# A change to a kernel

A Trainium2 kernel in raw Bass. Each change is traced through the code before it is run; then its result is given, and at the end why.

## The inputs

From the reference program:

~~~python
kernel_name = 'mk_flamingo_gated_d4_seqx_r8_309f21'
~~~

The reference program's inputs, by name, type and shape:

~~~text
x: float32 [2, 512, 128]
ctx_1024: float32 [2, 77, 128]
mask_Bx1xSxS2_if1: int32 [2, 1, 512, 77]
g_xattn: float32 [4]
g_ffn: float32 [4]
L0_xattn_w_sim: float32 [384]
L0_xattn_b_sim: float32 [1]
L0_xattn_W_qv: float32 [512, 128]
L0_xattn_b_qv: float32 [128]
L0_ffn_w1_shared: float32 [128, 512]
L0_ffn_w2_shared: float32 [512, 128]
L0_ffn_w1_routed: float32 [8, 128, 512]
L0_ffn_w2_routed: float32 [8, 512, 128]
L0_ffn_w_router: float32 [128, 8]
L1_xattn_Wq: float32 [128, 1024]
L1_xattn_Wk: float32 [128, 1024]
L1_xattn_Wv: float32 [128, 1024]
L1_xattn_Wo: float32 [1024, 128]
L1_ffn_w1: float32 [512, 128]
L1_ffn_b1: float32 [512]
L1_ffn_w2: float32 [128, 512]
L1_ffn_b2: float32 [128]
L2_xattn_Wq: float32 [128, 128]
L2_xattn_Wk: float32 [128, 128]
L2_xattn_Wv: float32 [128, 128]
L2_xattn_Wo: float32 [128, 128]
L2_xattn_bo: float32 [128]
L2_ffn_w_gate: float32 [512, 128]
L2_ffn_w_up: float32 [512, 128]
L2_ffn_w_down: float32 [128, 512]
L3_xattn_Wq: float32 [128, 128]
L3_xattn_bq: float32 [128]
L3_xattn_Wk: float32 [128, 128]
L3_xattn_bk: float32 [128]
L3_xattn_Wv: float32 [128, 128]
L3_xattn_bv: float32 [128]
L3_ffn_Wr: float32 [128, 8]
L3_ffn_br: float32 [8]
L3_ffn_W1: float32 [8, 128, 512]
L3_ffn_b1: float32 [8, 512]
L3_ffn_W2: float32 [8, 512, 128]
L3_ffn_b2: float32 [8, 128]
~~~

## The kernel

This version passes the check below. Parts that the changes do not touch are left out, as marked.

~~~python
from contextlib import ExitStack
import numpy as np
import concourse.bass as bass
from concourse import mybir
ALU = mybir.AluOpType
ACT = mybir.ActivationFunctionType
F32 = mybir.dt.float32
BF16 = mybir.dt.bfloat16
F32R = mybir.dt.float32r
I32 = mybir.dt.int32
U32 = mybir.dt.uint32
AX = mybir.AxisListType.X
P = 128
B, SEQ, D = 2, 512, 128
TB = SEQ // P
T = B * TB
R = 77
E = 8
FF = 512
C = FF // P
H = 16
HR = H * R
CH = -(-HR // P)
HB = 512 // R
HEADS = [(h, min(h + HB, H)) for h in range(0, H, HB)]
# ... lines 26 to 33 left out
PAIRS = 3
HALVES = [(h, min(h + 3, half + H // 2)) for half in (0, H // 2) for h in range(half, half + H // 2, 3)]
TCH = [(c, min(c + 4, CH)) for c in range(0, CH, 4)]
# ... lines 37 to 39 left out
EPS = 1e-5
# ... lines 41 to 44 left out
RAW = {"L1x": DH1, "L2x": DH2}
LAYERS = ["L0x", "L0f", "L1x", "L1f", "L2x", "L2f", "L3x", "L3f"]
class Ring:
# ... lines 48 to 51 left out
    def bank(self, key):
        return self.banks[self.use[key][0]]
    def full(self, key):
        return self.full_sems[self.use[key][0]]
    def free(self, key):
        return self.free_sems[self.use[key][0]]
# ... lines 58 to 61 left out
    def filled(self, key):
        return self.full(key), self.use[key][1] + 1
    def freed(self, key):
        return self.free(key), self.use[key][1] + 1
def bank_keys():
# ... lines 67 to 76 left out
    t += [("lnT", "L0f", b) for b in range(B)]
    s += [("router", 0), ("m1", 0), ("m1", PAIRS), ("router", 1), "rank"]
# ... lines 79 to 85 stand in the diff
        if j % 2 == 0 and j // 2 + 1 < len(GRP):
            t.append(("xgT", j // 2 + 1))
        if j < PAIRS:
# ... lines 89 to 93 left out
        elif j < PAIRS + B * len(TCH) + C + TB:
            o.append(("shy", 0, j - PAIRS - B * len(TCH) - C))
        if j >= 2:
# ... lines 97 to 118 stand in the diff
            s += [("maxT", 1), ("all", 1)]
            o += [("L1f", b) for b in range(B)]
    t += [("xqT", "L2f", 0), ("guT", 0), ("guT", 1), ("xqT", "L2f", 1)]
# ... lines 122 to 131 left out
def program(nc, a, out):
    ctx = ExitStack()
    with ctx:
        def sb(name, shape, dt=F32):
            return ctx.enter_context(nc.sbuf_tensor(name, shape, dt))
        def sem(name):
            return ctx.enter_context(nc.semaphore(name))
# ... lines 139 to 146 left out
        bo2 = sb("bo2", [P, D])
# ... lines 148 to 157 left out
        w2x = sb("w2x", [P, 4, D])
# ... lines 159 to 162 left out
        wr3 = sb("wr3", [P, E])
        br3 = sb("br3", [1, E])
# ... lines 165 to 172 stand in the diff
        before = sb("before", [P, P], BF16)
        onesb = sb("onesb", [P, P], BF16)
# ... lines 175 to 177 left out
        G = sb("G", [P, 8])
        minus_half = sb("minus_half", [P, TB])
# ... lines 180 to 184 left out
        k2blk = sb("k2blk", [P, B, H, R])
        v2 = sb("v2", [P, B, CH, D])
        k3T = sb("k3T", [P, B * R])
        m3 = sb("m3", [P, B * R])
        cb3 = sb("cb3_row", [1, B * R])
        v3 = sb("v3", [R, B, D])
# ... lines 191 to 198 left out
        bn = sb("bn", [P, T, 6])
        mv = sb("mv", [P, T, 2])
        rstd = sb("rstd", [P, T])
        less_means = sb("less_means", [P, T])
        shift = sb("shift", [P, T])
        var = sb("var", [P, B, TB])
        ln = sb("ln", [P, T, D])
        lnT = sb("lnT", [P, T, P])
        lnTf = lnT[:, :, :].rearrange("p t n -> p (t n)")
# ... lines 208 to 213 left out
        hqT, prodT = hq_prod[:, 0, :, :], hq_prod[:, 1, :, :]
# ... lines 215 to 240 left out
        xqT = sb("xqT", [P, T * P], BF16)
        hmax = sb("hmax", [P, B * C + 2])
# ... lines 243 to 251 left out
        pr = sb("pr", [P, 3, HR])
# ... lines 253 to 255 left out
        silu = pr[:, :, 0:FF]
        hqb = wkv1[:, :, :].rearrange("p w n -> p (w n)").bitcast(BF16).rearrange("p (c n) -> p c n", c=C)
        guT = hqb[:, :, :].rearrange("p c n -> p (c n)").rearrange("p (t c k) -> p t c k", t=T, c=C)
# ... lines 259 to 265 stand in the diff
        ctxTf = ctxT[:, :, :].rearrange("p b r -> p (b r)")
# ... lines 267 to 273 left out
        gy = ex_flat[:, 0:K2 * T * D].rearrange("p (k t d) -> p k t d", k=K2, t=T)
# ... lines 275 to 286 left out
        v2T = [wkv1[:, :, :].rearrange("p w n -> p (w n)")[:, 0:HR],
# ... lines 288 to 296 left out
        S = ring("S", banks[0:4], s_keys)
        TR = ring("T", banks[4:6], t_keys)
        O = ring("O", banks[6:8], o_keys)
# ... lines 300 to 311 left out
        v2T_ready = sem("v2T_ready")
# ... lines 313 to 321 left out
        combined = sem("combined")
# ... lines 323 to 329 left out
        ln_ready = sem("ln_ready")
        var_ready = sem("var_ready")
        rstd_ready = sem("rstd_ready")
# ... lines 333 to 343 left out
        pT_used = sem("pT_used")
        amax_ready = sem("amax_ready")
# ... lines 346 to 353 left out
        gq_ready = sem("gq_ready")
# ... lines 355 to 360 stand in the diff
        biased = sem("biased")
        stored = sem("stored")
        def ln_done(layer, b):
            if layer in LATE:
                return late_ln_ready, 2 * LATE.index(layer) + b + 1
            return ln_ready, 2 * LAYERS.index(layer) + b + 1
        def var_done(layer, b):
            return var_ready, 2 * LAYERS.index(layer) + b + 1
# ... lines 369 to 374 stand in the diff
            return pT_used, g + 1 - g // TB
        block = ctx.enter_context(nc.Block())
        @block.sync
        def _(sp):
            def ld(name, dst, src):
                sp.dma_start(dst, src).then_inc(ld_sem[name], 16)
# ... lines 381 to 447 left out
        def _(pool):
# ... lines 449 to 472 left out
            pool.affine_select(out=headmask[:, :], in_=headmask[:, :], compare_op=ALU.is_ge, fill=0.0,
# ... lines 474 to 480 stand in the diff
            pool.wait_ge(pool_step, 5)
            pool.affine_select(out=before[:, :], in_=onesb[:, :], compare_op=ALU.is_ge, fill=0.0,
                               base=-1, pattern=[[1, P]], channel_multiplier=-1).then_inc(const_ready, 1)
            def inverse_root(layer, first=0, last=B):
                for b in range(first, last):
                    pool.wait_ge(*var_done(layer, b))
                    pool.tensor_tensor(rstd[:, b * TB:b * TB + TB], var[:, b, :], minus_half[:, :],
                                       ALU.pow).then_inc(rstd_ready, 1)
            def root_and_shift(layer, b):
                ts = slice(b * TB, b * TB + TB)
                inverse_root(layer, b, b + 1)
                pool.wait_ge(rstd_ready, var_done(layer, b)[1])
                pool.tensor_tensor(shift[:, ts], less_means[:, ts], rstd[:, ts], ALU.mult).then_inc(shift_ready, 1)
            inverse_root("L0x")
            def add_bias(layer, bias, gate):
                first = (B + 1) * (layer == "L2x")
# ... lines 497 to 499 left out
                pool.wait_ge(biased, first + 1)
                for b in range(B):
                    rows = x[:, b * TB:b * TB + TB, :]
# ... lines 503 to 509 stand in the diff
                    pool.tensor_tensor(v, v, psums[:, n % 4, 1, :].unsqueeze(2).to_broadcast([P, H, R]),
                                       ALU.mult).then_inc(p_ready, 1)
# ... lines 512 to 525 left out
            for j in range(NB):
# ... lines 527 to 529 left out
                pool.indirect_dma_start(out=yt, out_offset=bass.IndirectOffsetOnAxis(ap=back[:, j:j + 1], axis=0),
                                        in_=ysb[:, j % 4, :], in_offset=None).then_inc(y_stored[j % 4], 16)
# ... lines 532 to 540 stand in the diff
            add_bias("L2x", bo2, 2)
            normalise("L2x", 2, T)
            inverse_root("L2f")
# ... lines 544 to 555 left out
        def _(act):
            def copy_out(ring_, key, dst, src):
                act.wait_ge(*ring_.filled(key))
                act.activation(dst, src, ACT.Copy).then_inc(ring_.free(key), 1)
            def copy_chunks(key, dst, c0, c1):
                bank = TR.bank(key)
                act.wait_ge(*TR.filled(key))
                full = min(c1, HR // P)
                ins = act.activation(dst[:, c0:full, :],
                                     bank[:, 0:(full - c0) * P].rearrange("p (c k) -> p c k", k=P), ACT.Copy)
                if full < c1:
                    ins = act.activation(dst[0:HR - full * P, full, :],
                                         bank[0:HR - full * P, (full - c0) * P:(full - c0 + 1) * P], ACT.Copy)
                ins.then_inc(TR.free(key), 1)
            def transposed(layer, b):
                copy_out(TR, ("lnT", layer, b), lnTf[:, b * SEQ:b * SEQ + SEQ], TR.bank(("lnT", layer, b))[:, :])
# ... lines 572 to 578 left out
            act.activation(G[:, :], gates[:, :], ACT.Tanh).then_inc(gates_ready, 1)
# ... lines 580 to 596 left out
            copy_out(S, "cw1", cw1[:, :, :], S.bank("cw1")[0:R, 0:B * D].rearrange("r (b d) -> r b d", b=B))
            probabilities(1)
            act.wait_ge(*S.freed(("all", "bat")))
# ... lines 600 to 610 stand in the diff
                                     accum_out=wq1_less[:, c:c + 1])
            ins.then_inc(wq1_ready, 1)
            act.wait_ge(wq1_ready, 1)
# ... lines 614 to 619 stand in the diff
            transposed("L0f", 1)
            act.wait_ge(gap_ready, 1)
            act.activation(tw[:, 1, :], tw[:, 0, :], ACT.Exp).then_inc(gap_exp, 1)
# ... lines 623 to 638 stand in the diff
                act.activation(hT[:, b, c, :], S.bank(key)[:, :], ACT.Silu).then_inc(S.free(key), 1)
# ... lines 640 to 645 left out
            for j in range(NB):
# ... lines 647 to 650 left out
                act.activation(hb[:, j % 3, :, :], S.bank(key)[:, :].rearrange("p (c k) -> p c k", c=C),
                               ACT.Silu).then_inc(S.free(key), 1)
# ... lines 653 to 656 left out
                elif j < PAIRS + B * len(TCH):
                    bb, i = divmod(j - PAIRS, len(TCH))
                    copy_chunks(("n1", bb, i), n1[:, bb, :, :], *TCH[i])
                elif j < PAIRS + B * len(TCH) + C:
                    shared_silu(0, j - PAIRS - B * len(TCH))
# ... lines 662 to 667 stand in the diff
            for k in range(K2):
# ... lines 669 to 695 stand in the diff
                    for i, (c0, c1) in enumerate(TCH):
                        if i == len(TCH) - 1 and n + 2 < T:
                            exps(n + 2)
# ... lines 699 to 701 left out
                    if layer == "L2x" and n == TB:
                        copy_out(O, ("L2x", 0), o2T[:, 0, :], O.bank(("L2x", 0))[:, :])
                if layer == "L2x":
# ... lines 705 to 710 stand in the diff
            for b in range(B):
                quantised("L1f", b)
            act.wait_ge(s1_ready, 1)
            for b in range(B):
                for c in range(C):
                    key = ("h1", b, c)
                    act.wait_ge(*S.filled(key))
                    act.activation(hT[:, b, c, :], S.bank(key)[:, :], ACT.Gelu, bias=wsc[:, 4 + c:5 + c],
                                   scale=wsc[:, 2:3]).then_inc(S.free(key), 1)
            load_table(4, ACT.Exp)
            act.wait_ge(h_scale, 1)
            act.activation(hT[:, 1, :, :], hT[:, 1, :, :], ACT.Identity, bias=magic[:, :],
                           scale=wsc[:, 10:11]).then_inc(h_rounded, 1)
            attention("L2x", (5, ACT.Silu))
            def gate_silu(n):
# ... lines 726 to 729 left out
                act.activation(silu[:, n % 2, :], S.bank(("gate", n))[:, :], ACT.Silu,
                               scale=tsc[:, 2, n:n + 1]).then_inc(S.free(("gate", n)), 1)
# ... lines 732 to 750 left out
            def late_rows(layer, b):
                act.wait_ge(shift_ready, 2 * LATE.index(layer) + b + 1)
                for n in range(b * TB, b * TB + TB):
                    ins = act.activation(ln[:, n, :], x[:, n, :], ACT.Identity, bias=shift[:, n:n + 1],
                                         scale=rstd[:, n:n + 1])
# ... lines 756 to 765 left out
            act.activation(guf[:, m % 4, :], guf[:, m % 4, :], ACT.Identity, bias=magic[:, :],
                           scale=tsc[:, 5, m:m + 1]).then_inc(last_rounded, 1)
# ... lines 768 to 775 left out
            def summed(b):
                key = ("lnT", "L3f", b)
                act.wait_ge(*TR.filled(key))
                act.activation(lnTf[:, b * SEQ:b * SEQ + SEQ], TR.bank(key)[:, :], ACT.Copy,
                               accum_out=sum3[:, b:b + 1]).then_inc(TR.free(key), 1)
            def relu(b, c):
                act.wait_ge(pick_ready, b + 1)
                key = ("h3", b, c)
                act.wait_ge(*S.filled(key))
                act.activation(hT[:, b, c, :], S.bank(key)[:, :], ACT.Relu,
# ... lines 786 to 796 stand in the diff
        @block.tensor
        def _(pe):
            def acquire(ring_, key):
                if ring_.reused(key):
                    pe.wait_ge(*ring_.freed_before(key))
                return ring_.bank(key)
            def transpose_rows(layer, b):
                key = ("lnT", layer, b)
                rows = x if layer in RAW else ln
                bank = acquire(TR, key)
                pe.wait_ge(*ln_done(layer, b))
                for t in range(TB):
                    ins = pe.transpose(bank[:, t * P:t * P + P], rows[:, b * TB + t, 0:D], ident[:, :])
                ins.then_inc(TR.full(key), 1)
            def columns_up(name, cols):
                bank = acquire(S, ("maxT", name))
                n = cols.shape[1]
                pe.transpose(bank[0:n, 0:P], cols, ident[:, :]).then_inc(S.full(("maxT", name)), 1)
# ... lines 815 to 826 left out
            def transpose_chunks(key, src, c0, c1, id_):
                bank = acquire(TR, key)
                for c in range(c0, c1):
                    n = min(P, HR - c * P)
                    ins = pe.transpose(bank[0:n, (c - c0) * P:(c - c0 + 1) * P], src[:, c * P:c * P + n], id_[:, :])
                ins.then_inc(TR.full(key), 1)
# ... lines 833 to 843 left out
            def idle_work(bank, n):
                for _ in range(n):
                    pe.matmul(bank[:, :].rearrange("p (c k) -> p c k", c=C), identb[:, :],
                              onesb[:, :].unsqueeze(1).to_broadcast([P, C, P]), start=True, stop=True)
# ... lines 848 to 924 left out
            def m3_and_v3():
                bank = acquire(S, "m3")
                pe.wait_ge(*S.freed("k3"))
                pe.matmul(bank[:, 0:B * R], w3x[:, 0, :], k3T[:, :], start=True, stop=True)
                pe.matmul(bank[0:1, B * R:2 * B * R], b3x[:, 0:1], k3T[:, :], start=True, stop=True).then_inc(S.full("m3"), 1)
                bank = acquire(S, "v3")
                for b in range(B):
                    pe.matmul(bank[0:R, b * D:b * D + D], ctxT[:, b, :], w3x[:, 2, :], start=True, stop=False)
                    ins = pe.matmul(bank[0:R, b * D:b * D + D], ones[0:1, 0:R], row_bv3[:, :], start=False, stop=True)
                ins.then_inc(S.full("v3"), 1)
# ... lines 935 to 972 left out
            pe.matmul(S.bank(("all", "w"))[:, 2:5], ones[:, :], wstat[:, 2:5],
                      start=True, stop=True).then_inc(S.full(("all", "w")), 1)
# ... lines 975 to 986 stand in the diff
                          start=True, stop=True).then_inc(S.full(("sh", b, c)), 1)
            def shared_down_part(t):
                bank = acquire(O, ("shy", 0, t))
# ... lines 990 to 993 left out
                ins.then_inc(O.full(("shy", 0, t)), 1)
            def shared_down(b):
# ... lines 996 to 1001 left out
                ins.then_inc(O.full(("shy", b)), 1)
# ... lines 1003 to 1025 left out
            for j in range(NB):
# ... lines 1027 to 1031 left out
                elif j < PAIRS + B * len(TCH):
                    bb, i = divmod(j - PAIRS, len(TCH))
                    pe.wait_ge(*S.freed(("n1T", len(HALVES) - 1)))
# ... lines 1035 to 1041 left out
            block_down(NB - 2)
            block_down(NB - 1)
# ... lines 1044 to 1072 stand in the diff
                        for c in range(CH):
                            k = min(P, HR - c * P)
                            ins = pe.matmul(o, prT[0:k, n % 2, c, :], n1[0:k, n // TB, c, :],
                                            start=(c == 0), stop=(c == CH - 1))
                    else:
                        for i in range(max(len(cs) for cs in QCH)):
                            for q, cs in enumerate(QCH):
                                if i < len(cs):
                                    c = cs[i]
# ... lines 1082 to 1088 stand in the diff
                    for t in range(TB):
# ... lines 1090 to 1119 stand in the diff
                    for i, (c0, c1) in enumerate(TCH):
                        if i == len(TCH) - 1:
# ... lines 1122 to 1134 left out
            attention("L1x")
            def total_max(i):
# ... lines 1137 to 1145 stand in the diff
            for b in range(B):
                pe.wait_ge(*TR.freed(("xqT", "L1f", b)))
                for c in range(C):
# ... lines 1149 to 1160 stand in the diff
                    n = b * TB + t
                    if t % 2 == 0:
# ... lines 1163 to 1166 left out
                ins.then_inc(O.full(("L1f", b)), 1)
            idle_work(acquire(TR, ("lnT", "L2x", 0)), 10)
            attention("L2x")
            def gate_and_up(n):
                pe.wait_ge(*TR.freed(("xqT", "L2f", n // TB)))
# ... lines 1172 to 1227 left out
            def down_3(b, i):
                pe.wait_ge(pick2_ready, b + 1)
                pe.wait_ge(*S.freed(("h3", b, C - 1)))
                bank = acquire(O, ("L3f", b, i))
                for t in range(2):
                    n = 2 * i + t
                    for c in range(C):
                        ins = pe.matmul(bank[:, t * D:t * D + D], hT[:, b, c, n * P:n * P + P],
                                        w2s[:, b, c * P:c * P + P], start=c == 0, stop=c == C - 1)
                ins.then_inc(O.full(("L3f", b, i)), 1)
# ... lines 1238 to 1281 left out
            attention_out_3(1)
# ... lines 1283 to 1292 stand in the diff
                down_3(1, i)
        @block.vector
        def _(dve):
            steps = [0]
            def step(ins):
                steps[0] += 1
                ins.then_inc(dve_step, 1)
                dve.wait_ge(dve_step, steps[0])
            def statistics(layer, b):
                for t in range(b * TB, b * TB + TB):
                    ins = dve.bn_stats(bn[:, t, :], x[:, t, :])
                step(ins)
                for t in range(b * TB, b * TB + TB):
                    ins = dve.bn_aggr(mv[:, t, :], bn[:, t, :])
                step(ins)
                dve.tensor_scalar(var[:, b, :], mv[:, b * TB:b * TB + TB, 1], EPS, float(RAW.get(layer, 1)), ALU.add,
                                  ALU.mult).then_inc(var_ready, 1)
            def less_mean(layer, b, out=ln):
                dve.wait_ge(rstd_ready, var_done(layer, b)[1])
# ... lines 1312 to 1315 left out
            def normalise(layer, b, out=ln):
                statistics(layer, b)
                less_mean(layer, b, out)
            def update(key, b, gate, src=None):
                rows = x[:, b * TB:b * TB + TB, :]
                dve.wait_ge(*O.filled(key))
                dve.scalar_tensor_tensor(rows, O.bank(key)[:, :].rearrange("p (t d) -> p t d", t=TB),
                                         G[:, gate:gate + 1], rows, ALU.mult, ALU.add).then_inc(O.free(key), 1)
                dve.wait_ge(*O.freed(key))
# ... lines 1325 to 1492 left out
            def add_shared(b):
                key = ("shy", b)
                rows = x[:, b * TB:b * TB + TB, :]
                dve.wait_ge(*O.filled(key))
                dve.scalar_tensor_tensor(rows, O.bank(key)[:, :].rearrange("p (t d) -> p t d", t=TB), G[:, 4:5], rows,
                                         ALU.mult, ALU.add).then_inc(O.free(key), 1)
                dve.wait_ge(*O.freed(key))
            def combine(b):
# ... lines 1501 to 1507 left out
                ins.then_inc(ln_ready, 1)
                dve.wait_ge(*ln_done("L1x", b))
            def add_shared_part(t):
                key = ("shy", 0, t)
                dve.wait_ge(*O.filled(key))
                dve.scalar_tensor_tensor(x[:, t, :], O.bank(key)[:, 0:D], G[:, 4:5], x[:, t, :],
                                         ALU.mult, ALU.add).then_inc(O.free(key), 1)
                dve.wait_ge(*O.freed(key))
            for j in range(NB):
# ... lines 1517 to 1521 left out
                    dve.wait_ge(y_stored[j % 4], 16 * (j // 4))
# ... lines 1523 to 1535 stand in the diff
                    h0, h1 = HEADS[i]
                    if i == 0 and n >= 4:
                        dve.wait_ge(*TR.filled(("pT", layer, n - 4, len(TCH) - 1)))
# ... lines 1539 to 1542 left out
                    dve.tensor_tensor(pr4[n % 4][:, h0 * R:h1 * R].rearrange("p (h r) -> p h r", h=h1 - h0), v,
                                      bc(pmax[:, n % 4, h0:h1], R), ALU.subtract).then_inc(S.free(key), 1)
# ... lines 1545 to 1551 left out
                for n in range(T):
                    early = 1 if n == 0 else 2
                    if n + 1 < T:
# ... lines 1555 to 1575 stand in the diff
                dve.tensor_reduce(hall[:, i:i + 1], S.bank(key)[0:1, 0:P], AX, ALU.max).then_inc(S.free(key), 1)
                key = ("all", i)
                dve.wait_ge(*S.filled(key))
                dve.tensor_scalar(scale, S.bank(key)[:, 0:1], 1e-6, 1.0 / QP, ALU.max, ALU.mult).then_inc(S.free(key), 1)
# ... lines 1580 to 1584 left out
            dve.tensor_scalar(xqb[:, 0:TB, :], qtmp[:, 0, :, :], MAGIC, None, ALU.subtract).then_inc(xq_ready, 1)
            dve.wait_ge(rounded, 1)
            dve.tensor_scalar(xqb[:, TB:T, :], qtmp[:, 1, :, :], MAGIC, None, ALU.subtract).then_inc(xq_ready, 1)
            step(dve.tensor_tensor(wsc[:, 2:3], wsc[:, 3:4], wsc[:, 0:1], ALU.mult))
            dve.tensor_scalar(wsc[:, 4:8], fb1[:, :], wsc[:, 2:3], None, ALU.mult).then_inc(s1_ready, 1)
            for b in range(B):
                for c in range(C):
                    dve.wait_ge(*S.freed(("h1", b, c)))
# ... lines 1593 to 1595 left out
            dve.tensor_reduce(hmax[:, B * C + 1:B * C + 2], hmax[:, 0:B * C], AX, ALU.max).then_inc(amax_ready, 1)
# ... lines 1597 to 1738 left out
            for b in range(B):
                for i in range(2):
# ... lines 1741 to 1743 left out
                    dve.scalar_tensor_tensor(x[:, ts, :],
                                             O.bank(key)[:, 0:2 * D].rearrange("p (t d) -> p t d", t=2),
                                             G[:, 7:8], x[:, ts, :], ALU.mult, ALU.add).then_inc(O.free(key), 1)
def layout(i):
    def rows(w, n):
# ... lines 1749 to 1752 left out
    return {
# ... lines 1754 to 1760 left out
        "w12_0": np.concatenate([f["L0_ffn_w1_routed"], w2], axis=2).reshape(8 * 128, 1024),
        "wqT1": rows(f["L1_xattn_Wq"].T, 8), "wk1": f["L1_xattn_Wk"], "wv1": f["L1_xattn_Wv"],
# ... lines 1763 to 1769 stand in the diff
        "wr3": f["L3_ffn_Wr"], "br3": f["L3_ffn_br"][None], "w1_3": f["L3_ffn_W1"].transpose(1, 0, 2),
# ... lines 1771 to 1787 left out
~~~

## The check

Each version is built for the chip and then run in the instruction-level simulator with its race detector on. The run must end, and the outputs must be finite and agree with the reference within bounds. A version can fail by a data race, a semaphore race, a deadlock, NaN or inf, wrong values, a read of memory that it has not written, or a refusal by the build. The simulator fills memory that was never written with NaN and refuses most reads of bytes that still belong to an earlier tile.

## Change 1, to the kernel above

~~~diff
--- before.py
+++ after.py
@@ -79,7 +79,7 @@
     s += [("kv1", 1, i) for i in range(3)]
     s += [("maxT", "w"), "perm"]
     s += [("m1", i + h) for i in range(1, PAIRS) for h in (0, PAIRS)]
-    s += [("all", "w"), "kv2", "k3", "m3", "v3"]
+    s += [("all", "w"), "kv2", "k3"]
     t.append(("xgT", 0))
     for j in range(NB):
         s.append(("bu", j))
@@ -97,22 +97,28 @@
             o.append(("dn", j - 2))
     o += [("dn", NB - 2), ("dn", NB - 1)]
     s += [("sh", 1, c) for c in range(C)]
+    s += ["m3", "v3"]
     o += [("shy", 1)]
     for layer in ("L1x", "L2x"):
-        t += [("lnT", layer, b) for b in range(B)]
+        t.append(("lnT", layer, 0))
+        if layer == "L1x":
+            t += [("m2", 0, i) for i in range(len(HEADS))]
+        t.append(("lnT", layer, 1))
+        if layer == "L2x":
+            t += [("v2", 1, i) for i in range(len(TCH))]
         for n in range(T):
-            if layer == "L2x" and n in (0, 2):
-                s.append(("q2", n // 2))
             s += [(layer, n, i) for i in range(len(HEADS))]
-        if layer == "L1x":
-            t += [("v2", b, i) for b in range(B) for i in range(len(TCH))]
         for n in range(T):
             t += [("pT", layer, n, i) for i in range(len(TCH))]
             if n % TB == 0:
                 o.append((layer, n // TB))
+            if layer == "L1x" and n == T - 1:
+                o.append((layer, B))
             if n % TB == TB - 1 and layer == "L2x":
                 o.append(("o2", n // TB))
         if layer == "L1x":
+            t += [("v2", 0, i) for i in range(len(TCH))]
+            t += [("m2", 1, i) for i in range(len(HEADS))]
             t += [("xqT", "L1f", b) for b in range(B)]
             s += [("maxT", 0), ("all", 0)]
             s += [("h1", b, c) for b in range(B) for c in range(C)]
@@ -165,8 +171,8 @@
         b1_3 = sb("b1_3", [P, E, C])
         ident = sb("ident", [P, P])
         identb = sb("identb", [P, P], BF16)
-        centre = sb("centre", [P, P])
         wq1_less = sb("wq1_less", [P, NK1])
+        wq2_less = sb("wq2_less", [P, 1])
         ones = sb("ones", [P, P])
         iota8 = sb("iota8", [P, E])
         iotaj = sb("iotaj", [P, NB])
@@ -259,7 +265,6 @@
         qtmp = wqT1[:, :, :].rearrange("p (b t) d -> p b t d", b=B)
         mask = att_all[:, 0:B * TB * R].rearrange("p (n r) -> p n r", r=R).bitcast(I32)
         cw1 = hqT[0:R, 0, 0:B * D].rearrange("r (b d) -> r b d", b=B)
-        q2T = hqT
         o2T = hqT
         w1s = prodT
         w2s = acc[:, :, :, :].rearrange("p b t d -> p b (t d)")
@@ -355,6 +360,9 @@
         last_rounded = sem("last_rounded")
         shift_ready = sem("shift_ready")
         wq1_ready = sem("wq1_ready")
+        wq2_ready = sem("wq2_ready")
+        last_var = sem("last_var")
+        last_root = sem("last_root")
         late_ln_ready = sem("late_ln_ready")
         pick_ready = sem("pick_ready")
         pick2_ready = sem("pick2_ready")
@@ -369,6 +377,10 @@
         def lnT_done(layer, b):
             return TR.freed(("lnT", layer, b))
         def pT_read(layer, n):
+            if layer == "L1x" and n == T - 2:
+                return O.filled((layer, 1))
+            if layer == "L1x" and n == T - 1:
+                return O.filled((layer, B))
             if n % TB == TB - 1:
                 return O.filled((layer, n // TB))
             g = T * (layer == "L2x") + n
@@ -474,7 +486,6 @@
                                base=DH2 - 1, pattern=[[DH2, H]], channel_multiplier=-1).then_inc(const_ready, 1)
             pool.wait_ge(const_ready, 2)
             pool.tensor_copy(identb[:, :], ident[:, :]).then_inc(const_ready, 1)
-            pool.tensor_scalar(centre[:, :], ident[:, :], -1.0 / D, None, ALU.add)
             pool.iota(iotaj[:, :], pattern=[[1, NB]], base=0, channel_multiplier=0,
                       allow_small_or_imprecise_dtypes=True).then_inc(const_ready, 1)
             pool.memset(onesb[:, :], 1.0).then_inc(pool_step, 1)
@@ -503,7 +514,7 @@
                     pool.wait_ge(*(ln_done(layer, b) if layer == "L0x" else lnT_done(layer, b)))
                     pool.tensor_tensor(rows, rows, bias[:, :].unsqueeze(1).to_broadcast([P, TB, D]),
                                        ALU.add).then_inc(biased, 1)
-            def normalise(layer, first=0, last=T):
+            def normalise(layer, first, last):
                 for n in range(first, last):
                     pool.wait_ge(p_recip, T * (layer == "L2x") + n + 1)
                     v = pr4[n % 4].rearrange("p (h r) -> p h r", h=H)
@@ -532,9 +543,18 @@
             inverse_root("L1x", 0, 1)
             pool.wait_ge(scaled, K2 * TB)
             pool.tensor_tensor(gy[:, 0, TB:T, :], gy[:, 0, TB:T, :], gy[:, 1, TB:T, :], ALU.add).then_inc(combined, 1)
+            pool.wait_ge(combined, 1)
+            pool.wait_ge(*O.freed(("shy", 1)))
+            pool.tensor_tensor(x[:, TB:T, :], x[:, TB:T, :], gy[:, 0, TB:T, :], ALU.add).then_inc(ln_ready, 1)
+            normalise("L1x", 0, 2)
             inverse_root("L1x", 1, B)
-            normalise("L1x")
-            inverse_root("L1f")
+            normalise("L1x", 2, T)
+            inverse_root("L1f", 0, 1)
+            pool.wait_ge(*var_done("L1f", 1))
+            pool.tensor_tensor(rstd[:, TB:T - 1], var[:, 1, 0:TB - 1], minus_half[:, 0:TB - 1],
+                               ALU.pow).then_inc(rstd_ready, 1)
+            pool.wait_ge(last_var, 1)
+            pool.tensor_tensor(rstd[:, T - 1:T], var[:, 1, TB - 1:TB], minus_half[:, 0:1], ALU.pow).then_inc(last_root, 1)
             pool.wait_ge(*loaded("l2x"))
             inverse_root("L2x")
             normalise("L2x", 0, 2)
@@ -600,11 +620,6 @@
             for b in range(B):
                 act.activation(bat[:, b, 8:12], bat[:, b, 8:12], ACT.Exp,
                                accum_out=bat[:, b, 2:3]).then_inc(bat_exp, 1)
-            def copy_heads(name, dst, first, last):
-                for i in [i + h for i in range(first, last) for h in (0, PAIRS)]:
-                    h0, h1 = HALVES[i]
-                    copy_out(S, (name, i), dst[:, :, h0 * R:h1 * R].rearrange("p b (h r) -> p h b r", r=R),
-                             S.bank((name, i))[:, 0:(h1 - h0) * B * R].rearrange("p (h b r) -> p h b r", b=B, r=R))
             act.wait_ge(*loaded("l1x"))
             for c in range(NK1):
                 ins = act.activation(pr[:, 2, c * D:c * D + D], wqT1[:, c, :], ACT.Copy, scale=-1.0 / D,
@@ -614,6 +629,11 @@
             for c in range(NK1):
                 ins = act.activation(wqT1[:, c, :], wqT1[:, c, :], ACT.Identity, bias=wq1_less[:, c:c + 1])
             ins.then_inc(wq1_ready, 1)
+            def copy_heads(name, dst, first, last):
+                for i in [i + h for i in range(first, last) for h in (0, PAIRS)]:
+                    h0, h1 = HALVES[i]
+                    copy_out(S, (name, i), dst[:, :, h0 * R:h1 * R].rearrange("p b (h r) -> p h b r", r=R),
+                             S.bank((name, i))[:, 0:(h1 - h0) * B * R].rearrange("p (h b r) -> p h b r", b=B, r=R))
             keys_values_1(0)
             transposed("L0f", 0)
             copy_heads("m1", m1, 0, 1)
@@ -623,16 +643,14 @@
             load_table(1, ACT.Silu)
             keys_values_1(1)
             copy_heads("m1", m1, 1, PAIRS)
-            act.wait_ge(*S.filled("kv2"))
-            act.activation(w2x[:, 0, :], S.bank("kv2")[:, 2 * B * R:2 * B * R + D], ACT.Copy)
             copy_out(S, "kv2", kv2T[:, :, :], S.bank("kv2")[:, 0:2 * B * R].rearrange("p (w r) -> p w r", w=2))
             act.wait_ge(*loaded("l3x"))
             act.wait_ge(*S.filled("k3"))
             act.activation(k3T[:, :], S.bank("k3")[:, 0:B * R], ACT.Identity, bias=b3x[:, 1:2]).then_inc(S.free("k3"), 1)
-            act.wait_ge(*S.filled("m3"))
-            act.activation(cb3[:, :], S.bank("m3")[0:1, B * R:2 * B * R], ACT.Copy)
-            act.activation(m3[:, :], S.bank("m3")[:, 0:B * R], ACT.Copy).then_inc(S.free("m3"), 1)
-            copy_out(S, "v3", v3[:, :, :], S.bank("v3")[0:R, 0:B * D].rearrange("r (b d) -> r b d", b=B))
+            act.activation(pr[:, 2, 0:D], w2x[:, 0, :], ACT.Copy, scale=-1.0 / D,
+                           accum_out=wq2_less[:, :]).then_inc(wq2_ready, 1)
+            act.wait_ge(wq2_ready, 1)
+            act.activation(w2x[:, 0, :], w2x[:, 0, :], ACT.Identity, bias=wq2_less[:, 0:1]).then_inc(wq2_ready, 1)
             def shared_silu(b, c):
                 key = ("sh", b, c)
                 act.wait_ge(*S.filled(key))
@@ -662,6 +680,10 @@
             for c in range(C):
                 shared_silu(1, c)
             load_table(2, ACT.Exp)
+            act.wait_ge(*S.filled("m3"))
+            act.activation(cb3[:, :], S.bank("m3")[0:1, B * R:2 * B * R], ACT.Copy)
+            act.activation(m3[:, :], S.bank("m3")[:, 0:B * R], ACT.Copy).then_inc(S.free("m3"), 1)
+            copy_out(S, "v3", v3[:, :, :], S.bank("v3")[0:R, 0:B * D].rearrange("r (b d) -> r b d", b=B))
             transposed("L1x", 0)
             act.wait_ge(pw_ready, 1)
             act.wait_ge(y_back[1], 16 * K2)
@@ -669,27 +691,30 @@
                 for t in range(TB, T):
                     act.activation(gy[:, k, t, :], gy[:, k, t, :], ACT.Identity,
                                    scale=pw[:, k, t:t + 1]).then_inc(scaled, 1)
+            def values_2(b):
+                for j, (c0, c1) in enumerate(TCH):
+                    copy_chunks(("v2", b, j), v2[:, b, :, :], c0, c1)
+            def scores_weights_2(b, i):
+                h0, h1 = HEADS[i]
+                copy_out(TR, ("m2", b, i), k2blk[:, b, h0:h1, :],
+                         TR.bank(("m2", b, i))[:, 0:(h1 - h0) * R].rearrange("p (h r) -> p h r", h=h1 - h0))
             def attention(layer, after):
                 def exps(n):
                     act.wait_ge(rstd_ready, var_done(layer, n // TB)[1])
                     act.wait_ge(*S.freed((layer, n, len(HEADS) - 1)))
                     act.activation(pr4[n % 4], pr4[n % 4], ACT.Exp, scale=rstd[:, n:n + 1]).then_inc(p_exp, 1)
-                def queries(b):
-                    copy_out(S, ("q2", b), q2T[:, b, :], S.bank(("q2", b))[:, :])
-                if layer == "L2x":
+                if layer == "L1x":
+                    scores_weights_2(0, 0)
+                    exps(0)
+                    scores_weights_2(0, 1)
+                    scores_weights_2(0, 2)
+                    transposed("L1x", 1)
+                else:
                     transposed("L2x", 0)
-                    queries(0)
-                exps(0)
-                if layer == "L2x":
+                    exps(0)
                     transposed("L2x", 1)
-                    queries(1)
-                    exps(1)
-                else:
-                    transposed("L1x", 1)
-                    exps(1)
-                    for bb in range(B):
-                        for j, (c0, c1) in enumerate(TCH):
-                            copy_chunks(("v2", bb, j), v2[:, bb, :, :], c0, c1)
+                    values_2(1)
+                exps(1)
                 for n in range(T):
                     if n >= 2:
                         act.wait_ge(*pT_read(layer, n - 2))
@@ -705,6 +730,9 @@
                     copy_out(O, ("L2x", 1), o2T[:, 1, :], O.bank(("L2x", 1))[:, :])
                     quantised("L2f", 0)
             attention("L1x", (3, ACT.Gelu))
+            values_2(0)
+            for i in range(len(HEADS)):
+                scores_weights_2(1, i)
             act.wait_ge(q_scale, 1)
             act.activation(qtmp[:, 1, :, :], ln[:, TB:T, :], ACT.Identity, bias=magic[:, :],
                            scale=wsc[:, 8:9]).then_inc(rounded, 1)
@@ -786,11 +814,9 @@
                                bias=b1s[:, b, c:c + 1]).then_inc(S.free(key), 1)
             summed(0)
             probability_columns(1)
-            relu(0, 0)
-            relu(0, 1)
+            for c in range(C):
+                relu(0, c)
             late_rows("L3f", 1)
-            relu(0, 2)
-            relu(0, 3)
             summed(1)
             for c in range(C):
                 relu(1, c)
@@ -975,12 +1001,10 @@
             pe.wait_ge(*loaded("l2x"))
             bank = acquire(S, "kv2")
             pe.matmul(bank[:, 0:B * R], w2x[:, 1, :], ctxTf, start=True, stop=True)
-            pe.matmul(bank[:, B * R:2 * B * R], w2x[:, 2, :], ctxTf, start=True, stop=True)
-            pe.matmul(bank[:, 2 * B * R:2 * B * R + D], centre[:, :], w2x[:, 0, :], start=True, stop=True).then_inc(S.full("kv2"), 1)
+            pe.matmul(bank[:, B * R:2 * B * R], w2x[:, 2, :], ctxTf, start=True, stop=True).then_inc(S.full("kv2"), 1)
             pe.wait_ge(*loaded("l3x"))
             bank = acquire(S, "k3")
             pe.matmul(bank[:, 0:B * R], w3x[:, 1, :], ctxTf, start=True, stop=True).then_inc(S.full("k3"), 1)
-            m3_and_v3()
             def shared_up_part(b, c):
                 bank = acquire(S, ("sh", b, c))
                 pe.matmul(bank[:, :], experts[:, E, 0, c * P:c * P + P], lnTf[:, b * SEQ:b * SEQ + SEQ],
@@ -1044,29 +1068,43 @@
             for c in range(C):
                 shared_up_part(1, c)
             shared_down(1)
-            idle_work(acquire(TR, ("lnT", "L1x", 0)), 8)
+            m3_and_v3()
             transpose_rows("L1x", 0)
-            idle_work(acquire(TR, ("lnT", "L1x", 1)), 3)
+            idle_work(acquire(TR, ("m2", 0, 0)), 3)
+            def values_2(b):
+                pe.wait_ge(v2T_ready, b + 1)
+                for j, (c0, c1) in enumerate(TCH):
+                    transpose_chunks(("v2", b, j), v2T[b], c0, c1, ident)
+            def scores_weights_2(b, i):
+                h0, h1 = HEADS[i]
+                bank = acquire(TR, ("m2", b, i))
+                pe.wait_ge(v2T_ready, b + 1)
+                pe.wait_ge(wq2_ready, 2)
+                pe.matmul(bank[:, 0:(h1 - h0) * R].rearrange("p (h r) -> p h r", h=h1 - h0), w2x[:, 0, :],
+                          k2blk[:, b, h0:h1, :], start=True, stop=True).then_inc(TR.full(("m2", b, i)), 1)
             def attention(layer):
-                def scores(n):
+                def scores(n, first=0, last=len(HEADS)):
                     if n == TB:
-                        pe.wait_ge(*(S.freed(("q2", 1)) if layer == "L2x" else lnT_done("L1x", 1)))
-                    for i, (h0, h1) in enumerate(HEADS):
+                        pe.wait_ge(*lnT_done(layer, 1))
+                    for i in range(first, last):
+                        h0, h1 = HEADS[i]
                         key = (layer, n, i)
                         bank = acquire(S, key)
                         o = bank[:, 0:(h1 - h0) * R]
                         if layer == "L1x":
                             ins = pe.matmul(o, lnT[:, n, :], m1[:, n // TB, h0 * R:h1 * R], start=True, stop=True)
                         else:
-                            pe.matmul(o, q2T[:, n // TB, n % TB * P:(n % TB + 1) * P],
+                            pe.matmul(o, lnT[:, n, :],
                                       k2blk[:, n // TB, h0:h1, :], start=True, stop=False)
                             ins = pe.matmul(o.rearrange("p (h r) -> p h r", h=h1 - h0), identb[:, :],
                                             penalty[:, n, :].unsqueeze(1).to_broadcast([P, h1 - h0, R]),
                                             start=False, stop=True)
                         ins.then_inc(S.full(key), 1)
                 def weighted(n):
-                    key = (layer, n // TB)
-                    bank = acquire(O, key) if n % TB == 0 else O.bank(key)
+                    alone = layer == "L1x" and n == T - 1
+                    key = (layer, B if alone else n // TB)
+                    bank = acquire(O, key) if n % TB == 0 or alone else O.bank(key)
+                    last = n % TB == TB - 1 or layer == "L1x" and n == T - 2
                     o = bank[:, n % TB * P:(n % TB + 1) * P]
                     pe.wait_ge(*TR.freed(("pT", layer, n, len(TCH) - 1)))
                     if layer == "L1x":
@@ -1082,7 +1120,7 @@
                                     k, d = min(P, HR - c * P), slice(q * QD, q * QD + QD)
                                     ins = pe.matmul(o[d, :], v2[0:k, n // TB, c, d], prT[0:k, n % 2, c, :],
                                                     start=(i == 0), stop=(i == len(cs) - 1))
-                    ins.then_inc(O.full(key) if n % TB == TB - 1 else pT_used, 1)
+                    ins.then_inc(O.full(key) if last else pT_used, 1)
                 def project(b):
                     bank = acquire(O, ("o2", b))
                     pe.wait_ge(*O.freed(("L2x", b)))
@@ -1090,30 +1128,25 @@
                         o = bank[:, t * D:t * D + D]
                         ins = pe.matmul(o, o2T[:, b, t * P:t * P + P], w2x[:, 3, :], start=True, stop=True)
                     ins.then_inc(O.full(("o2", b)), 1)
-                def queries(b):
-                    bank = acquire(S, ("q2", b))
-                    pe.wait_ge(*lnT_done("L2x", b))
-                    pe.matmul(bank[:, :], w2x[:, 0, :], lnTf[:, b * SEQ:b * SEQ + SEQ],
-                              start=True, stop=True).then_inc(S.full(("q2", b)), 1)
-                if layer == "L2x":
+                if layer == "L1x":
+                    pe.wait_ge(*lnT_done("L1x", 0))
+                    scores(0)
+                    scores_weights_2(0, 0)
+                    scores(1, 0, 1)
+                    scores_weights_2(0, 1)
+                    scores(1, 1)
+                    scores_weights_2(0, 2)
+                    transpose_rows("L1x", 1)
+                else:
                     transpose_rows("L2x", 0)
                     idle_work(acquire(TR, ("lnT", "L2x", 1)), 3)
-                    queries(0)
-                    idle_work(acquire(TR, ("lnT", "L2x", 1)), 3)
                     pe.wait_ge(pen_ready, 1)
-                    pe.wait_ge(*S.freed(("q2", 0)))
-                else:
-                    pe.wait_ge(*lnT_done("L1x", 0))
-                scores(0)
-                scores(1)
-                transpose_rows(layer, 1)
-                if layer == "L2x":
-                    queries(1)
-                else:
-                    for bb in range(B):
-                        pe.wait_ge(v2T_ready, bb + 1)
-                        for j, (c0, c1) in enumerate(TCH):
-                            transpose_chunks(("v2", bb, j), v2T[bb], c0, c1, ident)
+                    pe.wait_ge(*TR.freed(("m2", 1, len(HEADS) - 1)))
+                    pe.wait_ge(*lnT_done("L2x", 0))
+                    scores(0)
+                    scores(1)
+                    transpose_rows("L2x", 1)
+                    values_2(1)
                 scores(2)
                 for n in range(T):
                     pe.wait_ge(p_ready, T * (layer == "L2x") + n + 1)
@@ -1137,9 +1170,12 @@
                 pe.wait_ge(amax_ready, i + 1)
                 columns_up(i, hmax[:, B * C + i:B * C + i + 1])
                 spread(i, hall[0:1, i:i + 1]).then_inc(S.full(("all", i)), 1)
-            idle_work(acquire(S, ("maxT", 0)), 14)
+            values_2(0)
+            for i in range(len(HEADS)):
+                scores_weights_2(1, i)
+            idle_work(acquire(S, ("maxT", 0)), 4)
             total_max(0)
-            idle_work(acquire(TR, ("xqT", "L1f", 0)), 5)
+            idle_work(acquire(TR, ("xqT", "L1f", 0)), 3)
             for b in range(B):
                 transpose_quantised("L1f", b)
             pe.wait_ge(wq_ready, 1)
@@ -1149,12 +1185,12 @@
                     bank = acquire(S, ("h1", b, c))
                     pe.matmul(bank[:, :], fw1q[:, c * P:c * P + P], xqT[:, b * SEQ:b * SEQ + SEQ],
                               start=True, stop=True).then_inc(S.full(("h1", b, c)), 1)
-            idle_work(acquire(S, ("maxT", 1)), 7)
-            total_max(1)
-            idle_work(acquire(O, ("L1f", 0)), 4)
             for b in range(B):
                 pe.matmul(acquire(O, ("L1f", b))[:, :].rearrange("p (t d) -> p t d", t=TB), ones[0:1, :],
                           b2_1[0:1, :].unsqueeze(1).to_broadcast([1, TB, D]), start=True, stop=False)
+            idle_work(acquire(S, ("maxT", 1)), 2)
+            total_max(1)
+            idle_work(acquire(TR, ("lnT", "L2x", 0)), 4)
             for b in range(B):
                 bank = O.bank(("L1f", b))
                 for t in range(TB):
@@ -1283,10 +1319,10 @@
             idle_work(acquire(S, ("h3", 0, 0)), 5)
             for c in range(C):
                 up_3(0, c)
+            down_3(0, 0)
             transpose_rows("L3f", 1)
-            down_3(0, 0)
+            down_3(0, 1)
             pick(1)
-            down_3(0, 1)
             for c in range(C):
                 up_3(1, c)
             for i in range(2):
@@ -1523,13 +1559,8 @@
                 dve.wait_ge(*O.filled(key))
                 dve.tensor_copy(ysb[:, j % 4, :], O.bank(key)[:, 0:D]).then_inc(O.free(key), 1)
             combine(0)
+            add_shared(1)
             statistics("L1x", 0)
-            add_shared(1)
-            def second_rows_1():
-                dve.wait_ge(combined, 1)
-                dve.tensor_tensor(x[:, TB:T, :], x[:, TB:T, :], gy[:, 0, TB:T, :], ALU.add).then_inc(ln_ready, 1)
-                dve.wait_ge(*ln_done("L1x", 1))
-                statistics("L1x", 1)
             def attention(layer):
                 base = T * (layer == "L2x")
                 def less_max(n, i):
@@ -1555,21 +1586,41 @@
                         for i in range(early):
                             less_max(n + 1, i)
                     sums(n)
-                    if layer == "L1x" and n == 0:
-                        second_rows_1()
+                    if layer == "L1x" and n == 1:
+                        dve.wait_ge(*ln_done("L1x", 1))
+                        statistics("L1x", 1)
                     if n + 1 < T:
                         for i in range(early, len(HEADS)):
                             less_max(n + 1, i)
-            def finish_l1x(b):
-                update(("L1x", b), b, 1)
-                normalise("L1f", b)
-                dve.wait_ge(*ln_done("L1f", b))
-                step(dve.tensor_reduce(hmax[:, 2 * b:2 * b + 1], ln[:, b * TB:b * TB + TB, :].rearrange("p t d -> p (t d)"),
+            def finish_l1x(part, first, last, counted, root):
+                key, t0, n = ("L1x", part), first % TB, last - first
+                rows = x[:, first:last, :]
+                dve.wait_ge(*O.filled(key))
+                dve.scalar_tensor_tensor(rows, O.bank(key)[:, t0 * D:(t0 + n) * D].rearrange("p (t d) -> p t d", t=n),
+                                         G[:, 1:2], rows, ALU.mult, ALU.add).then_inc(O.free(key), 1)
+                dve.wait_ge(*O.freed(key))
+                for t in range(first, last):
+                    ins = dve.bn_stats(bn[:, t, :], x[:, t, :])
+                step(ins)
+                for t in range(first, last):
+                    ins = dve.bn_aggr(mv[:, t, :], bn[:, t, :])
+                step(ins)
+                dve.tensor_scalar(var[:, first // TB, t0:t0 + n], mv[:, first:last, 1], EPS, None,
+                                  ALU.add).then_inc(counted, 1)
+                dve.wait_ge(*root)
+                for t in range(first, last):
+                    ins = dve.tensor_scalar(ln[:, t, :], x[:, t, :], mv[:, t, 0:1], rstd[:, t:t + 1],
+                                            ALU.subtract, ALU.mult)
+                step(ins)
+                if part < B:
+                    dve.engine_nop().then_inc(ln_ready, 1)
+                step(dve.tensor_reduce(hmax[:, part:part + 1], ln[:, first:last, :].rearrange("p t d -> p (t d)"),
                                        AX, ALU.max, apply_absolute_value=True))
             attention("L1x")
-            finish_l1x(0)
-            finish_l1x(1)
-            dve.tensor_tensor(hmax[:, B * C:B * C + 1], hmax[:, 0:1], hmax[:, 2:3], ALU.max).then_inc(amax_ready, 1)
+            finish_l1x(0, 0, TB, var_ready, (rstd_ready, var_done("L1f", 0)[1]))
+            finish_l1x(1, TB, T - 1, var_ready, (rstd_ready, var_done("L1f", 1)[1]))
+            finish_l1x(B, T - 1, T, last_var, (last_root, 1))
+            dve.tensor_reduce(hmax[:, B * C:B * C + 1], hmax[:, 0:B + 1], AX, ALU.max).then_inc(amax_ready, 1)
             def total_scale(i, scale):
                 key = ("maxT", i)
                 dve.wait_ge(*S.filled(key))
@@ -1763,7 +1814,7 @@
         "wo1": rows(f["L1_xattn_Wo"], 8),
         "fw1": f["L1_ffn_w1"].T, "fb1": f["L1_ffn_b1"].reshape(4, 128).T, "fw2": rows(f["L1_ffn_w2"].T, 4),
         "b2_1": f["L1_ffn_b2"],
-        "w2x": np.stack([f["L2_xattn_W" + k].T for k in "qkvo"], axis=1), "bo2": f["L2_xattn_bo"],
+        "w2x": np.stack([f["L2_xattn_Wq"]] + [f["L2_xattn_W" + k].T for k in "kvo"], axis=1), "bo2": f["L2_xattn_bo"],
         "fw_gu": np.stack([f["L2_ffn_w_gate"].T, f["L2_ffn_w_up"].T], axis=1), "fw_d": rows(f["L2_ffn_w_down"].T, 4),
         "w3x": np.stack([f["L3_xattn_Wq"], f["L3_xattn_Wk"].T, f["L3_xattn_Wv"].T], axis=1),
         "b3x": np.stack([f["L3_xattn_bq"], f["L3_xattn_bk"]], axis=1), "bv3": f["L3_xattn_bv"][None],
~~~

### Trace

1. Inventory, in diff order.
- Key lists: "m3" and "v3" move behind ("sh",1,c). TR gains m2 keys and splits v2 by batch. S loses q2. O gains ("L1x", B).
- Buffers: centre and q2T go; wq2_less [P,1] comes.
- Semaphores: wq2_ready, last_var and last_root are new.
- pT_read: two new early returns for L1x.
- Pool: centre removed; the x add for batch 1 moves here; L1f roots split 4 + 3 + 1.
- ACT: w2x[:,0,:] gets its row mean removed; m3/v3 copies move; values_2 and scores_weights_2 are new; relu is reordered.
- PE: kv2 shrinks; m3_and_v3 moves; L2x scores read lnT and k2blk; weighted gets `alone` and `last`; idle counts and biases move.
- DVE: statistics L1x 1 moves to n == 1; finish_l1x runs in three parts.
- Host: Wq is stored untransposed.

2. Constants: HEADS is (0,6),(6,12),(12,16), TCH is (0,4),(4,8),(8,10), T = 8, TB = 4. LAYERS gives L1x counts 5 and 6, L1f 7 and 8.

3. Is the folded query right? The host gives w2x[:,0,:] as [out, in]. ACT copies it with scale -1/D and accumulates into wq2_less, waits wq2_ready 1, then adds that bias, so each row loses its mean over `in`. The matmul with lhsT w2x[:,0,:] and rhs k2blk gives [in, h r], and lnT.T times that is the score. The largest moving size is 6*77 = 462, within one bank. PE waits wq2_ready 2 before the read, and the copy back over k2blk waits on TR.filled. The arithmetic holds. The lines that first write k2blk and v2T are left out, as is the memory behind v2T[1].

4. Does ln_ready keep its order? combine(0) brings it to 5 and waits. add_shared(1) then frees ("shy",1). Pool waits for `O.freed(("shy", 1))` before its increment to 6, and DVE waits for 6 at n == 1 before later increments. No two increments race. var_ready 6 follows, so Pool's `inverse_root("L1x", 1, B)`, placed after normalise of rows 0 and 1, needs only sums(0) and sums(1). Those need exps(1), which needs transposed("L1x",1) and hence ln_ready 6, already given. That start makes progress.

5. TR order in L1x: lnT 0, m2 (0,0), (0,1), (0,2), lnT 1, then pT. PE fills and ACT drains in that order. ACT's exps(0) between (0,0) and (0,1) needs S.freed(L1x,0,2), which follows scores(0), already issued. With 4 S banks, (1,1) takes the bank of (0,0), freed by DVE's less_max(0,0). No cycle.

6. O ring: (L1x,0), (L1x,1), (L1x,2) take alternate banks, so weighted(7) waits for (L1x,0) to be freed. That is done by finish_l1x(0), after DVE's attention loop. The loop's last TR wait is pT(3), not weighted(7). Row 7 is written at columns 384..511 and read with t0 = 3, n = 1. It agrees.

7. ln_ready 8 rises before row 7 of ln is written. Is it read too soon? ACT's read of ln[:, TB:T, :] follows `act.wait_ge(q_scale, 1)`, and the maximum that feeds amax_ready reads hmax[:,0:3], after part B. The last row is covered. last_var and last_root each count once.

8. pT_used. PE now does
`ins.then_inc(O.full(key) if last else pT_used, 1)`
with `last = n % TB == TB - 1 or layer == "L1x" and n == T - 2`. By hand in L1x: n = 0,1,2 give 1,2,3; n = 3 goes to O.full; n = 4,5 give 4,5; n = 6 now goes to O.full; n = 7 goes to O.full. L1x ends at 5. Before the change n = 6 incremented pT_used, so it ended at 6.

9. Does the wait side follow? pT_read ends in `g = T * (layer == "L2x") + n` and the unchanged `return pT_used, g + 1 - g // TB`. For L1x, n = 0..5 ask for 1,2,3,(O),4,5, matching; n = 6 and 7 are special returns. For L2x, n = 0 is g = 8, asking 9 - 2 = 7. The actual count after weighted(0) in L2x is 6.

10. L2x table. Increments: n = 0→6, 1→7, 2→8, 3→O.full, 4→9, 5→10, 6→11. Waits: n = 0 asks 7, n = 1 asks 8, n = 2 asks 9, n = 3 uses O.filled, n = 4 asks 10, n = 5 asks 11. Every pT_used wait asks for one increment too many.

11. Can PE supply it? ACT runs `if n >= 2: act.wait_ge(*pT_read(layer, n - 2))` before its copies of pT(n). At n = 2 it needs weighted(1) and at n = 3 weighted(2); whether these get through depends on the placement of weighted in left-out lines. At n = 4 it asks for 9, which in L2x comes only from weighted(4). Before its matmuls weighted(4) has to pass `pe.wait_ge(*TR.freed(("pT", layer, n, len(TCH) - 1)))`, the release by ACT's copy of pT(4)'s last chunk. ACT has not copied pT(4), since it stands at the wait. weighted(3) adds nothing to pT_used. PE and ACT wait on each other whatever the left-out placement is.

12. Could another increment fill the gap? The old count fitted exactly (6 in L1x, 7th at L2x n = 0), which makes a hidden one before L2x unlikely.

13. Remaining places. values_2(0) precedes the h1 matmuls, and the hqb bytes overlying v2T[0] are for L1f hidden values, after S.freed of h1; the write itself is left out. Matmuls complete in program order, as the TensorE page of the Trainium skill states, so h1's release covers those transposes. In L2x, TR order lnT 0, lnT 1, v2 (1,*), pT agrees on PE and ACT. m3/v3 order agrees in S, PE and ACT.

14. Weighing: the left-out v2T[1] alias is unseen and cannot carry a verdict. The lost pT_used increment is certain on every schedule and stops ACT in L2x by n = 4 at the latest. The forecast is a deadlock.

Verdict before the run: it deadlocks (chance of passing: 4 in 100).

### Result

The version deadlocked.

~~~text
DeadlockException: Deadlock detected!
simulate(): machine quiescent with 56 timeline(s) still parked — deadlock:
  core 0 I-1226: parked on SemWait { wait: SyncWait { sync_type: semaphore, id: 189, ant_name: Some("pT_used"), wait_mode: sem_ge_imm, wait_value: Some(7), wait_reg: None }, receive_overhead_ns: 4 }
  core 0 I-2682: parked on SemWait { wait: SyncWait { sync_type: semaphore, id: 110, ant_name: Some("T0_free"), wait_mode: sem_ge_imm, wait_value: Some(37), wait_reg: None }, receive_overhead_ns: 29 }
  core 0 I-3941: parked on SemWait { wait: SyncWait { sync_type: semaphore, id: 186, ant_name: Some("p_exp"), wait_mode: sem_ge_imm, wait_value: Some(13), wait_reg: None }, receive_overhead_ns: 7 }
[cut]
~~~

## Trying a fix

Steps 8 to 11 found this: the message's `pT_used` wait for 7 is ACT's L2x wait for row 0, whose increment is now the 6th. `pT_read` must ask one less throughout L2x; mending its last return covers every such wait and keeps the split of `weighted`.

~~~diff
--- before.py
+++ after.py
@@ -385,5 +385,5 @@
                 return O.filled((layer, n // TB))
             g = T * (layer == "L2x") + n
-            return pT_used, g + 1 - g // TB
+            return pT_used, g + 1 - g // TB - (layer == "L2x")
         block = ctx.enter_context(nc.Block())
         @block.sync
~~~

L2x rows 0, 1, 2, 4, 5 and 6 now ask for 6, 7, 8, 9, 10 and 11, exactly the counts that `weighted` gives; L1x still asks 1 to 5. No count is asked early, so no slot of `prT` is overwritten too soon. The remaining risk lies in what the deadlock hid: the late read of `v2T[1]`, whose memory is left out, and the reordered third layer. The run should pass. Chance of passing: 83 in 100.

The patched version passed the check.

The run confirms that the corrected count ends the deadlock and that the reorders which the forecast feared pass; the patched version was not run on a chip. It cures the fault and gives up nothing. One more `pT_used` increment by PE between the two attention calls would also restore the count. The forecast's row 6 gets 11 from the formula, but the printed `pT_read(layer, n - 2)` goes only to row 5.

## Why change 1 failed

A threshold must not exceed the count that can be reached without passing that wait; the rule comes from the code. Before the change, `g // TB` took off exactly one row in every four, the row that signals `O.full` instead of `pT_used`, so one formula fitted both layers. A chip would hang too: the debugging page of the Trainium skill lists unsatisfiable semaphore waits as a cause of hangs. Not run on a chip.

The trace in hindsight. The forecast was right, and by the real cause. Steps 8 to 10 decided it, and they hold.

Step 11 left the stopping trip open because the placement of `weighted` is left out, and bounded it at n = 4. The message's wait is the one that ACT makes at n = 2, within that bound.

Step 12, on hidden increments, is settled by that stop and by the patched version, whose only change is the subtraction of one in L2x. Its pass also supports the orders in steps 4 to 7 and 13 in the simulator. The `v2T[1]` memory in steps 3 and 14 and the `hqb` write in step 13 rested on left-out lines; the run showed no second fault there.

To carry over. When a change sends one trip's increment of a shared counting semaphore to another semaphore, recount the formula of every later wait, including the next call of the same function, and not only the trips given a special return.
